# A change to a kernel

A Trainium2 kernel in raw Bass. Each change is traced through the code before it is run; then its result is given, and at the end why.

## The inputs

The reference program's inputs, by name, type and shape:

~~~text
x: float32 [8, 192, 64, 64]
L0_conv_w1: float32 [24, 192]
L0_conv_b1: float32 [24]
L0_conv_a1: float32 [1]
L0_conv_w2: float32 [24, 192]
L0_conv_b2: float32 [24]
L0_conv_a2: float32 [1]
L0_conv_wa: float32 [192, 192]
L0_conv_ba: float32 [192]
L0_conv_aa: float32 [1]
L1_conv_m0: float32 [192, 3, 1]
L1_conv_m1: float32 [192, 3, 3]
L1_conv_m2: float32 [192, 3, 3]
L1_conv_m3: float32 [192, 1, 3]
L1_conv_b0: float32 [192, 3, 1]
L1_conv_b1: float32 [192, 3, 1]
L1_conv_b2: float32 [192, 3, 1]
L1_conv_b3: float32 [192, 1, 1]
L1_conv_f0: float32 [192, 3, 1]
L1_conv_f1: float32 [192, 3, 1]
L1_conv_f2: float32 [192, 3, 1]
~~~

## The kernel

This version passes the check below. Parts that the changes do not touch are left out, as marked.

~~~python
from contextlib import ExitStack
import concourse.bass as bass
from concourse import mybir
ALU = mybir.AluOpType
ACT = mybir.ActivationFunctionType
F32 = mybir.dt.float32
F16 = mybir.dt.float16
AX_X = mybir.AxisListType.X
B, C, HW = 8, 192, 64 * 64
CR = C // 8
P = 128
HALF = C // 2
N = 512
BLOCKS = HW // N
NT = N // P
MT = HW // P
PAIRS = MT // 2
MAXES = NT * BLOCKS
SUB = 32
VW = C + 2
EPS = 1e-5
LN2 = 0.6931471805599453
ESHIFT = 14 * LN2
BIG = 4096.0
PER_STEP = 3
QK_BANKS = BLOCKS
V_BANKS = PAIRS
BANKS = QK_BANKS + V_BANKS
COL_B, COL_A, COL_AA, COL_M = range(4)
NCOLS = 4
STACK_DMAS = 5
CONST_DMAS = 10
G = 32
GROUPS = C // G
HID = 3
HR = HID * G
CHUNKS = 4
UN = CHUNKS * N
WCOLS = HR + HR + G
SC_SP0, SC_BL, SC_BU, SC_C1, SC_C2, SC_T1, SC_T2, SC_C3 = range(WCOLS, WCOLS + 8)
WROW = WCOLS + 8
UNITS = 2 * GROUPS
SLOTS = UNITS * CHUNKS
M0, M1, M2, M3 = 0, 3, 12, 21
M1C, M2C, M3C = 24, 27, 30
M0R, M1R, M2R = 31, 32, 35
NM = 38
F0O, F1O, F2O = 0, 1, 2
NF = 3
B0, B1, B2, B3, B0O, B1O, B2O = 0, 3, 6, 9, 10, 11, 12
NB = 13
SETUP_STEPS = 9 + 2
COEF_STEPS = 3 * 6 + 9 * 6 + 7
STAT_STEPS = 11
H2_SLOTS = 4
STATS_AT = 32
START = 1
MAX_STEPS = 6
FIRST_MAX = 2
FIRST_STEP = 4
FIRST_SPLIT = FIRST_MAX + MAXES // FIRST_STEP
def first_maxes(v):
    start = FIRST_STEP * (v - FIRST_MAX)
    return range(start, start + FIRST_STEP) if FIRST_MAX <= v < FIRST_SPLIT else ()
def program(nc, x, wqk, wv, cols, g6, eye, diag, mraw, fraw, braw, out):
    x_rows = x.rearrange("b c h w -> (b c) (h w)")
    out_rows = out.rearrange("b c h w -> (b c) (h w)")
    with ExitStack() as ctx:
        def sb(name, shape, dt=F32):
            return ctx.enter_context(nc.sbuf_tensor(name, shape, dt))
        def sem(name):
            return ctx.enter_context(nc.semaphore(name))
        x_sb = sb("x_sb", [HALF, 2, HW])
        xn = sb("xn", [HALF + 1, 2, HW])
        wqk_sb = sb("wqk_sb", [HALF, 2, P])
        wv_sb = sb("wv_sb", [HALF + 1, 2, C])
        cols_sb = sb("cols_sb", [P, NCOLS])
        ncols = sb("ncols", [P, NCOLS])
        g6_sb = sb("g6_sb", [HALF, HALF])
        eye_sb = sb("eye_sb", [P, P])
        eye16 = sb("eye16", [P, P], F16)
        diag_sb = sb("diag_sb", [P, G])
        stats = sb("stats", [HALF, 2, BLOCKS, 6])
        mv = sb("mv", [HALF, 2, 2])
        gmean = sb("gmean", [HALF, 2])
        gvar = sb("gvar", [HALF, 2])
        gstd = sb("gstd", [HALF, 2])
        rstd = sb("rstd", [HALF, 2])
        tmp_a = sb("tmp_a", [HALF, 2])
        tmp_b = sb("tmp_b", [HALF, 2])
        mxp = sb("mxp", [P, NT, BLOCKS])
        mx = sb("mx", [P, NT])
        negm = sb("negm", [P, NT])
        rest = sb("rest", [P, NT])
        mparts = sb("mparts", [P, 3, NT], F16)
        mrows = sb("mrows", [3 * NT, P], F16)
        rden = sb("rden", [P, NT])
        w_all = sb("w_all", [P, GROUPS, WROW])
        msp = sb("msp", [P, GROUPS, NM])
        fth = sb("fth", [P, GROUPS, NF])
        bra = sb("bra", [P, GROUPS, NB])
        sp_abs = sb("sp_abs", [P, GROUPS, NM])
        sp_e = sb("sp_e", [P, GROUPS, NM])
        sp_u = sb("sp_u", [P, GROUPS, NM])
        sp_l = sb("sp_l", [P, GROUPS, NM])
        coef = sb("coef", [P, GROUPS, HID])
        c1_all = sb("c1_all", [P, GROUPS, HID])
        c2_all = sb("c2_all", [P, GROUPS, HID])
        prod = sb("prod", [P, GROUPS])
        arena = sb("arena", [P, 30720])
        place = [0]
        def take(words):
            place[0] += words
            return arena[:, place[0] - words:place[0]]
# ... lines 115 to 126 left out
        x4 = take(2 * UN).rearrange("p (s n) -> p s n", s=2)
        t0 = take(2 * 2 * UN).rearrange("p (s d n) -> p s d n", s=2, d=2)
# ... lines 129 to 140 left out
        ps = ctx.enter_context(nc.psum_tensor("ps", [P, 8, N], F32))
        def own_banks(g):
            return 4 + 2 * (g % 2)
        consts_in = sem("consts_in")
        set_step = sem("set_step")
        coef_step = sem("coef_step")
        set_act = sem("set_act")
# ... lines 148 to 181 left out
        t0_ready = sem("t0_ready")
# ... lines 183 to 198 left out
        HALF_UNITS, THIRD_UNITS = UNITS // 2 * 16, UNITS // 3 * 16
        def settle(eng):
            eng.wait_ge(consts_in, CONST_DMAS * 16)
        block = ctx.enter_context(nc.Block())
        @block.sync
        def _(sp):
            for h in range(2):
                sp.dma_start(x_sb[:, h, :], x_rows[h * HALF:(h + 1) * HALF, :]).then_inc(x_in[h], 16)
            for dst, src in ((msp[:, :, :], mraw), (fth[:, :, :], fraw), (g6_sb[:, :], g6),
                             (wqk_sb[:, :, :], wqk.rearrange("(h p) n -> p h n", h=2)), (cols_sb[:, :], cols),
                             (wv_sb[0:HALF, :, :], wv[0:C, :].rearrange("(h p) n -> p h n", h=2)),
                             (wv_sb[HALF:HALF + 1, 1, :], wv[C:C + 1, :]),
                             (eye_sb[:, :], eye), (diag_sb[:, :], diag), (bra[:, :, :], braw)):
                sp.dma_start(dst, src).then_inc(consts_in, 16)
            def image(b, row, last):
                for j in range(0, BLOCKS, 2):
                    sp.wait_ge(qk_done, b * QK_BANKS + j + 2)
                    for stack, to, start, rows in ((kst, 0, 0, 2), (qst, 2, 2, 2), (kst, 2, 0, 2), (qst, 0, 3, 1),
                                                   (qst, 1, 2, 1)):
                        sp.dma_start(stack[to * SUB:(to + rows) * SUB, j * N:(j + 2) * N],
                                     kq[start * SUB:(start + rows) * SUB, j * N:(j + 2) * N]).then_inc(stacks_in, 16)
                sp.wait_ge(max_rows, b * BLOCKS + 1)
                sp.dma_start(qst[CR:CR + 3, 0:N].rearrange("r (t n) -> r t n", t=NT),
                             mrows[:, :]).then_inc(max_in, 16)
                with sp.Fori(1, BLOCKS) as j:
                    col = sp.compute_val(j * N)
                    sp.wait_ge(max_rows, b * BLOCKS + j + 1)
                    sp.dma_start(qst[CR:CR + 3, bass.ds(col, N)].rearrange("r (t n) -> r t n", t=NT),
                                 mrows[:, :]).then_inc(max_in, 16)
                for u in range(UNITS):
                    s, half = u % 2, u // (UNITS // 2)
                    c0 = (u // 2) * G - half * HALF
                    if u % (UNITS // 2) < 2:
                        sp.wait_ge(xn_ready, b * 8 + 5 + 2 * half + s)
                    if u >= 2:
                        tanh_read = sp.compute_val(b * (SLOTS // 2) + (u - 1) * CHUNKS // 2)
                        side_read = sp.compute_val(b * UNITS + u - 1)
                        settle(sp)
                        sp.wait_ge(t0_ready, tanh_read)
                        sp.wait_ge(x_side, side_read)
                    for k in range(4):
                        sp.dma_start(x4[k * G:(k + 1) * G, s, :], xn[c0:c0 + G, half, s * UN:(s + 1) * UN]
                                     ).then_inc(x4_in[s], 16)
                    if u >= 3:
                        store(b, row, u - 3)
                    load_x2(b, u)
                    if u == UNITS // 2 + 1 and not last:
                        next_x(b, row, 0)
                if not last:
                    next_x(b, row, 1)
                for u in range(UNITS - 3, UNITS):
                    store(b, row, u)
            def load_x2(b, u):
                s, half = u % 2, u // (UNITS // 2)
                c0 = (u // 2) * G - half * HALF
                for k in range(CHUNKS):
                    sp.dma_start(x2t[k * G:(k + 1) * G, u % 3, :],
                                 x_sb[c0:c0 + G, half, s * UN + k * N:s * UN + (k + 1) * N]
                                 ).then_inc(x2t_in[u % 3], 16)
            def next_x(b, row, h):
                come = sp.compute_val(b * THIRD_UNITS * CHUNKS + (h + 1) * THIRD_UNITS // 2 * CHUNKS)
                settle(sp)
                for s in range(3):
                    sp.wait_ge(x2t_in[s], come)
                sp.dma_start(x_sb[:, h, :], x_rows[bass.ds(row + (2 + h) * HALF, HALF), :]).then_inc(x_in[h], 16)
            def store(b, row, u):
                sp.wait_ge(res_ready, b * UNITS + u + 1)
                sp.dma_start(out_rows[bass.ds(row + (u // 2) * G, G), (u % 2) * UN:(u % 2 + 1) * UN]
                             .rearrange("c (k n) -> k c n", k=CHUNKS), res[:, u % 2, :]).then_inc(stored[u % 2], 16)
            with sp.Fori(0, B - 1) as b:
                image(b, sp.compute_val(b * C), False)
            image(B - 1, (B - 1) * C, True)
            for s in range(2):
                sp.wait_ge(stored[s], B * HALF_UNITS)
        @block.gpsimd
        def _(pool):
# ... lines 275 to 277 left out
            steps = [0]
            def setup(ins):
                steps[0] += 1
                ins.then_inc(coef_step, 1)
                pool.wait_ge(coef_step, steps[0])
            def mul_add(acc, start, factors):
                for n, (a, c) in enumerate(factors):
                    setup(pool.tensor_tensor(prod[:, :], a, c, ALU.mult))
                    setup(pool.tensor_tensor(acc, start if n == 0 else acc, prod[:, :], ALU.add))
            pool.wait_ge(set_gp, 1)
            pool.wait_ge(set_step, SETUP_STEPS)
            for i in range(HID):
                setup(pool.tensor_tensor(coef[0:HR, :, i], msp[0:HR, :, M1C + i], fth[0:HR, :, F0O], ALU.mult))
# ... lines 291 to 311 left out
            for g in range(GROUPS):
                for i in range(HID):
                    pool.tensor_scalar(w_all[:, g, i * G:(i + 1) * G], diag_sb[:, :], coef[:, g, i:i + 1], None,
                                       ALU.mult)
                    pool.tensor_scalar(w_all[0:HR, g, HR + i * G:HR + (i + 1) * G], diag_sb[0:HR, :],
                                       msp[0:HR, g, M2C + i:M2C + i + 1], None, ALU.mult)
                ins = pool.tensor_scalar(w_all[0:HR, g, 2 * HR:WCOLS], diag_sb[0:HR, :],
                                         msp[0:HR, g, M3C:M3C + 1], None, ALU.mult)
            ins.then_inc(set_gp, 1)
            with pool.Fori(0, B) as b:
                pool.memset(v_sb[:, :, C:VW], 1.0).then_inc(ones_col, 1)
                for n in range(V_BANKS):
                    pool.wait_ge(v_hi, b * V_BANKS + n + 1)
                    pool.tensor_tensor(v_sb[:, 2 * n:2 * n + 2, VW:VW + C],
                                       p_val[:, n % 2, 0:2 * C].rearrange("p (k n) -> p k n", k=2),
                                       v_sb[:, 2 * n:2 * n + 2, 0:C], ALU.subtract).then_inc(v_done, 1)
                def tail(u):
                    s = u % 2
                    pool.wait_ge(lu_ready, b * UNITS + u + 1)
                    if u >= 1:
                        pool.wait_ge(sign_ready, b * UNITS + u)
                    pool.tensor_tensor(lu_sum, lu[:, s, 0, :], lu[:, s, 1, :], ALU.add).then_inc(sum_ready, 1)
                    pool.wait_ge(sign_ready, b * UNITS + u + 1)
                    if u >= 1:
                        pool.wait_ge(sig_ready, b * UNITS + u)
                    pool.tensor_tensor(signed[:, 0, :], lu[:, s, 0, :], lu_sign, ALU.mult)
                    pool.tensor_tensor(signed[:, 1, :], lu[:, s, 1, :], lu_sign, ALU.mult).then_inc(signed_ready, 1)
                for u in range(UNITS):
                    tail(u)
        @block.scalar
        def _(act):
            act.wait_ge(consts_in, CONST_DMAS * 16)
            act.activation(fth[:, :, :], fth[:, :, :], ACT.Tanh).then_inc(set_act, 1)
            act.wait_ge(set_step, 1)
            act.activation(sp_e[:, :, :], sp_abs[:, :, :], ACT.Exp, scale=-1.0).then_inc(set_act, 1)
            act.wait_ge(set_step, 2)
            act.activation(sp_l[:, :, :], sp_u[:, :, :], ACT.Ln).then_inc(set_act, 1)
            act.wait_ge(set_step, SETUP_STEPS)
            def deviation(b, k):
                act.wait_ge(stat_step, b * 2 * STAT_STEPS + k * STAT_STEPS + 6)
                act.activation(gstd[:, :], gvar[:, :], ACT.Sqrt).then_inc(stat_std, 1)
            def image(b, last):
                for n in range(QK_BANKS):
                    act.wait_ge(proj_mm, b * BANKS + n + 1)
                    if n >= 2:
                        act.wait_ge(proj_val, b * BANKS + n - 1)
                    act.activation(p_pos[:, n % 2, :], ps[:, n % 4, :], ACT.Relu, bias=cols_sb[:, COL_B:COL_B + 1])
                    act.activation(p_neg[:, n % 2, :], ps[:, n % 4, :], ACT.Relu, bias=ncols[:, COL_B:COL_B + 1],
                                   scale=-1.0).then_inc(proj_act, 1)
                for v in range(V_BANKS + 1):
                    n = QK_BANKS + v
                    if v < V_BANKS:
                        act.wait_ge(proj_mm, b * BANKS + n + 1)
                        act.wait_ge(proj_val, b * BANKS + n - 1)
                        act.activation(p_pos[:, n % 2, 0:2 * C], ps[:, n % 4, 0:2 * C], ACT.Relu)
                        act.activation(p_neg[:, n % 2, 0:2 * C], ps[:, n % 4, 0:2 * C], ACT.Relu,
                                       scale=-1.0).then_inc(proj_act, 1)
                    if v >= 1:
                        act.wait_ge(proj_val, b * BANKS + n)
# ... lines 371 to 373 left out
                def exps(pairs, q):
                    sc = ps[:, 2 * (q % 2):2 * (q % 2) + 2, :]
                    act.wait_ge(scored, pairs + q + 1)
                    if q >= 4:
                        act.wait_ge(summed, pairs + q - 3)
                    act.activation(e_hi[:, q % 4, :].rearrange("p (k n) -> p k n", k=2), sc, ACT.Exp)
                    if q >= 2:
                        act.wait_ge(lo_ready, pairs + q - 1)
                    act.activation(e_32[:, q % 2, :].rearrange("p (k n) -> p k n", k=2), sc,
                                   ACT.Exp).then_inc(full_ready, 1)
                def normalise(b, j, slot):
                    act.wait_ge(den_ready, b * BLOCKS + j + 1)
                    act.wait_ge(out_turn, b * 2 * BLOCKS + 2 * j + START)
                    for t in range(NT):
                        ins = act.activation(o_sb[:, slot, t, :],
                                             ps[:, own_banks(slot) + t // 2, (t % 2) * 256:(t % 2) * 256 + C],
                                             ACT.Copy, scale=rden[:, t:t + 1])
                    ins.then_inc(out_norm, 1)
                def body(before, parity, first, last):
                    pairs = act.compute_val(b * BLOCKS * PAIRS + before * PAIRS)
                    for p in range(PAIRS):
                        if p == 0 and not first:
                            normalise(b, before, 1 - parity)
                        if p + 2 < PAIRS or not last:
                            exps(pairs, (0 if first else PAIRS) + p + 2)
                pairs0 = act.compute_val(b * BLOCKS * PAIRS)
                exps(pairs0, 0)
                exps(pairs0, 1)
                body(0, 0, True, False)
                with act.Fori(0, (BLOCKS - 2) // 2) as jj:
                    body(act.compute_val(jj * 2), 1, False, False)
                    body(act.compute_val(jj * 2 + 1), 0, False, False)
                body(BLOCKS - 2, 1, False, True)
                normalise(b, BLOCKS - 1, 1)
                deviation(b, 1)
                def first_tanh(c):
                    u, k = c // CHUNKS, c % CHUNKS
                    s, g = u % 2, u // 2
                    if k == 0:
                        act.wait_ge(x4_in[s], b * HALF_UNITS * 4 + 64 * (u // 2 + 1))
                        if u >= 2:
                            act.wait_ge(h1_mm, b * SLOTS + CHUNKS * (u - 1))
                    for d, col in ((0, SC_BL), (1, SC_BU)):
                        ins = act.activation(t0[0:HR, s, d, k * N:(k + 2) * N], x4[0:HR, s, k * N:(k + 2) * N],
                                             ACT.Tanh, bias=w_all[0:HR, g, col:col + 1],
                                             scale=w_all[0:HR, g, SC_SP0:SC_SP0 + 1])
                    ins.then_inc(t0_ready, 1)
                def tanh(c, dst, bank, col, before, after):
                    g = c // CHUNKS // 2
                    act.wait_ge(before, b * SLOTS + c + 1)
                    act.activation(dst[0:HR, c % 2, :, :], ps[0:HR, bank:bank + 2, :], ACT.Tanh,
                                   bias=w_all[0:HR, g, col:col + 1]).then_inc(after, 1)
                def logits(u):
                    act.wait_ge(h3_mm, b * UNITS + u + 1)
                    if u >= 2:
                        act.wait_ge(signed_ready, b * UNITS + u - 1)
                    act.activation(lu[:, u % 2, :, :], ps[:, 6:8, :], ACT.Identity,
                                   bias=w_all[:, u // 2, SC_C3:SC_C3 + 1]).then_inc(lu_ready, 1)
                def sign(u):
                    act.wait_ge(sum_ready, b * UNITS + u + 1)
                    if u >= 1:
                        act.wait_ge(signed_ready, b * UNITS + u)
                    act.activation(lu_sign, lu_sum, ACT.Sign).then_inc(sign_ready, 1)
                def sigmoid(u):
                    act.wait_ge(signed_ready, b * UNITS + u + 1)
                    if u >= 1:
                        act.wait_ge(dif_ready, b * UNITS + u)
                    act.activation(sig[:, :, :], signed[:, :, :], ACT.Sigmoid, scale=-1.0).then_inc(sig_ready, 1)
                act.wait_ge(coef_step, COEF_STEPS)
                first_tanh(0)
                for s in range(SLOTS + 6):
                    if s < SLOTS:
                        tanh(s, t1, 2 * (s % 3), SC_C1, h1_mm, t1_ready)
                    if 1 <= s <= SLOTS:
                        tanh(s - 1, t2, 2 * ((s - 1) % 3), SC_C2, h2_mm, t2_ready)
                    if s % 2 == 0 and s + 2 < SLOTS:
                        first_tanh(s + 2)
                    u = (s - 5) // CHUNKS
                    if s >= 5 and u < UNITS:
                        if (s - 5) % CHUNKS == 0:
                            logits(u)
                        if (s - 5) % CHUNKS == 1:
                            sign(u)
                        if (s - 5) % CHUNKS == 2:
                            if u == UNITS - 1 and not last:
                                deviation(act.compute_val(b + 1), 0)
                            sigmoid(u)
            deviation(0, 0)
            with act.Fori(0, B - 1) as b:
                image(b, False)
            image(B - 1, True)
        @block.vector
        def _(dve):
            steps = [0]
            def setup(ins):
                steps[0] += 1
                ins.then_inc(set_step, 1)
                dve.wait_ge(set_step, steps[0])
            dve.wait_ge(consts_in, CONST_DMAS * 16)
            setup(dve.scalar_tensor_tensor(sp_abs[:, :, :], msp[:, :, :], -1.0, msp[:, :, :], ALU.mult, ALU.max))
            dve.wait_ge(set_act, 2)
            setup(dve.tensor_scalar(sp_u[:, :, :], sp_e[:, :, :], 1.0, None, ALU.add))
            dve.wait_ge(set_act, 3)
            setup(dve.tensor_scalar(sp_abs[:, :, :], sp_u[:, :, :], 1.0, 1e-30, ALU.subtract, ALU.max))
            setup(dve.reciprocal(sp_abs[:, :, :], sp_abs[:, :, :]))
            setup(dve.tensor_tensor(sp_abs[:, :, :], sp_abs[:, :, :], sp_e[:, :, :], ALU.mult))
            setup(dve.tensor_tensor(sp_l[:, :, :], sp_l[:, :, :], sp_abs[:, :, :], ALU.mult))
            setup(dve.scalar_tensor_tensor(sp_u[:, :, :], sp_u[:, :, :], 1.0, sp_e[:, :, :], ALU.is_equal, ALU.mult))
            setup(dve.tensor_tensor(sp_l[:, :, :], sp_l[:, :, :], sp_u[:, :, :], ALU.add))
            setup(dve.scalar_tensor_tensor(msp[:, :, :], msp[:, :, :], 0.0, sp_l[:, :, :], ALU.max, ALU.add))
            setup(dve.tensor_scalar(ncols[:, :], cols_sb[:, :], -1.0, None, ALU.mult))
            setup(dve.tensor_copy(eye16[:, :], eye_sb[:, :]))
            assert steps[0] == SETUP_STEPS, steps[0]
            def groupnorm(b, k):
                base = dve.compute_val(b * 2 * STAT_STEPS + k * STAT_STEPS)
                n = [0]
                def step(ins):
                    n[0] += 1
                    ins.then_inc(stat_step, 1)
                    dve.wait_ge(stat_step, base + n[0])
                dve.bn_aggr(mv[:, 0, :], stats[:, 0, :, :])
                step(dve.bn_aggr(mv[:, 1, :], stats[:, 1, :, :]))
                dve.wait_ge(stat_mm, b * 4 + 2 * k + 1)
                step(dve.tensor_copy(gmean[:, :], ps[0:HALF, 0, 0:2]))
                step(dve.tensor_tensor(tmp_a[:, :], mv[:, :, 0], gmean[:, :], ALU.subtract))
                step(dve.tensor_tensor(tmp_b[:, :], tmp_a[:, :], tmp_a[:, :], ALU.mult))
                step(dve.tensor_tensor(tmp_a[:, :], tmp_b[:, :], mv[:, :, 1], ALU.add))
                dve.wait_ge(stat_mm, b * 4 + 2 * k + 2)
                step(dve.tensor_scalar(gvar[:, :], ps[0:HALF, 1, 0:2], EPS, None, ALU.add))
                dve.wait_ge(stat_std, b * 2 + k + 1)
                step(dve.reciprocal(rstd[:, :], gstd[:, :]))
                step(dve.tensor_tensor(tmp_a[:, :], rstd[:, :], rstd[:, :], ALU.mult))
                step(dve.tensor_tensor(tmp_b[:, :], tmp_a[:, :], gvar[:, :], ALU.mult))
                step(dve.tensor_scalar(tmp_a[:, :], tmp_b[:, :], -0.5, 1.5, ALU.mult, ALU.add))
                step(dve.tensor_tensor(rstd[:, :], rstd[:, :], tmp_a[:, :], ALU.mult))
                assert n[0] == STAT_STEPS
                for n in range(4):
                    h, c = (n % 2, n // 2) if k == 0 else (n // 2, n % 2)
                    dve.tensor_scalar(xn[0:HALF, h, c * UN:(c + 1) * UN], x_sb[:, h, c * UN:(c + 1) * UN],
                                      gmean[:, h:h + 1], rstd[:, h:h + 1], ALU.subtract, ALU.mult
                                      ).then_inc(xn_ready, 1)
            def statistics(b, h, j):
                if j == 0:
                    dve.wait_ge(x_in[h], b * 16 + 16)
                ins = dve.bn_stats(stats[:, h, j, :], x_sb[:, h, j * N:(j + 1) * N])
                if j == BLOCKS - 1:
                    ins.then_inc(x_stat, 1)
            def first_norm(b):
                stat_now = dve.compute_val(b * 2 + 2)
                settle(dve)
                dve.wait_ge(x_stat, stat_now)
                groupnorm(b, 0)
            def image(b, last):
                def reduce(base, m):
                    dve.wait_ge(max_mm, base + m + 1)
                    dve.tensor_reduce(mxp[:, m // BLOCKS, m % BLOCKS:m % BLOCKS + 1], ps[:, 4 + bank_of[0] + m % 2, :],
                                      AX_X, ALU.max).then_inc(max_red, 1)
                bank_of = [0]
                def split_max(g, base):
                    st = dve.compute_val(g * MAX_STEPS)
                    n = [0]
                    def step(ins):
                        n[0] += 1
                        ins.then_inc(max_step, 1)
                        dve.wait_ge(max_step, st + n[0])
# ... lines 539 to 546 left out
                def rows_out(g, bank, first=False):
                    dve.wait_ge(max_turn, g + 1)
                    if not first:
                        dve.wait_ge(max_in, g * 16)
                    dve.tensor_copy(mrows[:, :], ps[0:3 * NT, bank, 0:P // 2].bitcast(F16)).then_inc(max_rows, 1)
                blocks0 = dve.compute_val(b * BLOCKS)
                maxes0 = dve.compute_val(b * BLOCKS * MAXES)
                for n in range(BANKS):
# ... lines 555 to 563 left out
                    dve.scalar_tensor_tensor(p_val[:, s, 0:w], p_neg[:, s, 0:w], ncols[:, col:col + 1],
                                             p_pos[:, s, 0:w], ALU.mult, ALU.add).then_inc(proj_val, 1)
                    if v < 0:
                        dve.wait_ge(proj_val, b * BANKS + n + 1)
# ... lines 568 to 570 left out
                        dve.scalar_tensor_tensor(parts, parts, cols_sb[:, COL_M:COL_M + 1], p_val[:, s, :],
                                                 ALU.mult, ALU.add).then_inc(qk_done, 1)
                    else:
                        for m in first_maxes(v)[::2]:
                            dve.wait_ge(max_mm, maxes0 + m + 2)
                            dve.tensor_reduce(mxp[:, m // BLOCKS, m % BLOCKS:m % BLOCKS + 2],
                                              ps[:, 4 + m % 4:6 + m % 4, :], AX_X, ALU.max).then_inc(max_red, 2)
                        if v == FIRST_SPLIT:
                            split_max(blocks0, maxes0)
                        if v == FIRST_SPLIT + 1:
                            rows_out(blocks0, own_banks(0), True)
                def low(pairs, q):
                    dve.wait_ge(full_ready, pairs + q + 1)
                    dve.tensor_tensor(e_lo[:, q % 4, :], e_32[:, q % 2, :], e_hi[:, q % 4, :],
                                      ALU.subtract).then_inc(lo_ready, 1)
                def denominators(j, bank):
                    dve.wait_ge(summed, b * BLOCKS * PAIRS + j * PAIRS + PAIRS)
                    dve.wait_ge(out_norm, b * BLOCKS + j + START)
                    sums = ps[:, bank:bank + 2, :].rearrange("p k (t n) -> p k t n", t=2)
                    dve.reciprocal(rden[:, :].rearrange("p (k t) -> p k t", k=2), sums[:, :, :, C]
                                   ).then_inc(den_ready, 1)
                def add_half(j, col, h, bank):
                    dve.wait_ge(out_turn, b * 2 * BLOCKS + 2 * j + h + 1 + START)
                    xs = x_sb[:, h, bass.ds(col, N)]
                    dve.tensor_tensor(xs, ps[0:HALF, bank, :], xs, ALU.add).then_inc(x2_ready, 1)
                    dve.wait_ge(x2_ready, b * 2 * BLOCKS + 2 * j + h + 1 + START)
                    dve.bn_stats(stats[:, h, bass.ds(j, 1), :].rearrange("p a n -> p (a n)"), xs).then_inc(x2_stat, 1)
                def body(before, parity, first, last):
                    j = before + (0 if first else 1)
                    pairs = dve.compute_val(b * BLOCKS * PAIRS + j * PAIRS)
                    maxes = dve.compute_val(b * BLOCKS * MAXES + j * MAXES + MAXES)
                    nxt = dve.compute_val(b * BLOCKS + j + 1)
                    col = dve.compute_val(before * N)
                    free = own_banks(1 - parity)
                    bank_of[0] = free - 4
                    for p in range(PAIRS):
                        if p == 0 and not first:
                            denominators(before, free)
                        if p == 12 and not last:
                            rows_out(nxt, free)
                        if p + 1 < PAIRS or not last:
                            low(pairs, p + 1)
                        if not last:
                            for m in range(PER_STEP * p, min(PER_STEP * (p + 1), MAXES)):
                                reduce(maxes, m)
                            if p == 11:
                                split_max(nxt, maxes)
                        if not first and p in (13, 14):
                            add_half(before, col, p - 13, free + 1 - (p - 13))
# ... lines 620 to 630 left out
                groupnorm(b, 1)
                def gate(c, t, dst, slots, col, before, after):
                    bank = 2 * (c % 3)
                    dve.wait_ge(before, b * SLOTS + c + 1)
                    dve.scalar_tensor_tensor(dst[0:HR, c % slots, :, :], t[0:HR, c % 2, :, :],
                                             w_all[0:HR, c // CHUNKS // 2, col:col + 1], ps[0:HR, bank:bank + 2, :],
                                             ALU.mult, ALU.add).then_inc(after, 1)
                def result(u):
                    s = u % 2
                    dve.wait_ge(sig_ready, b * UNITS + u + 1)
                    if u >= 1:
                        dve.wait_ge(res_ready, b * UNITS + u)
                    dve.tensor_tensor(dif, sig[:, 1, :], sig[:, 0, :], ALU.subtract).then_inc(dif_ready, 1)
                    dve.wait_ge(dif_ready, b * UNITS + u + 1)
                    dve.scalar_tensor_tensor(dif, dif, -1.0, dif, ALU.mult, ALU.max).then_inc(size_ready, 1)
                    dve.wait_ge(size_ready, b * UNITS + u + 1)
                    dve.wait_ge(x2t_in[u % 3], b * THIRD_UNITS * CHUNKS + 16 * CHUNKS * (u // 3 + 1))
                    if u >= 2:
                        dve.wait_ge(stored[s], b * HALF_UNITS + 16 * (u // 2))
                    dve.scalar_tensor_tensor(res[:, s, :], dif, 1e-6, x2t[:, u % 3, :], ALU.max,
                                             ALU.add).then_inc(res_ready, 1)
                def side(u, d):
                    s = u % 2
                    if d == 0:
                        dve.wait_ge(x4_in[s], b * HALF_UNITS * 4 + 64 * (u // 2 + 1))
                        if u >= 2:
                            dve.wait_ge(h1_mm, b * SLOTS + CHUNKS * (u - 1))
                    ins = dve.tensor_scalar(t0[HR:P, s, d, :], x4[HR:P, s, :], 0.5, None,
                                            ALU.subtract if d == 0 else ALU.add)
                    if d == 1:
                        ins.then_inc(x_side, 1)
# ... lines 662 to 664 left out
                following = None if last else dve.compute_val(b + 1)
                for s in range(SLOTS + 1):
                    if s < SLOTS:
                        if s >= 2:
                            dve.wait_ge(h2_mm, b * SLOTS + s - 1)
                        gate(s, t1, h1, 2, SC_T1, t1_ready, h1_ready)
                    if 1 <= s <= SLOTS:
                        if s > H2_SLOTS:
                            dve.wait_ge(h3_mm, b * UNITS + (s - 1 - H2_SLOTS) // CHUNKS + 1)
                        gate(s - 1, t2, h2, H2_SLOTS, SC_T2, t2_ready, h2_ready)
                    if s % CHUNKS in (1, 2) and s // CHUNKS + 1 < UNITS:
                        side(s // CHUNKS + 1, s % CHUNKS - 1)
                    if s >= 8 and (s - 8) % CHUNKS == 0 and (s - 8) // CHUNKS < UNITS - 2:
                        result((s - 8) // CHUNKS)
                    if not last and STATS_AT <= s < STATS_AT + BLOCKS:
                        statistics(following, 0, s - STATS_AT)
                    if not last and s >= SLOTS - 3:
                        statistics(following, 1, s - SLOTS + 3)
                result(UNITS - 2)
                if not last:
                    for j in range(3 + 1, BLOCKS):
                        statistics(following, 1, j)
                    first_norm(following)
                result(UNITS - 1)
            for h in range(2):
                for j in range(BLOCKS):
                    statistics(0, h, j)
            first_norm(0)
            with dve.Fori(0, B - 1) as b:
                image(b, False)
            image(B - 1, True)
        @block.tensor
        def _(pe):
            pe.wait_ge(consts_in, CONST_DMAS * 16)
            pe.wait_ge(set_gp, 1)
            pe.wait_ge(set_step, SETUP_STEPS)
            def averages(b, k):
                pe.wait_ge(stat_step, b * 2 * STAT_STEPS + k * STAT_STEPS + 1)
                pe.matmul(ps[0:HALF, 0, 0:2], g6_sb[:, :], mv[:, :, 0], start=True, stop=True
                          ).then_inc(stat_mm, 1)
                pe.wait_ge(stat_step, b * 2 * STAT_STEPS + k * STAT_STEPS + 5)
                pe.matmul(ps[0:HALF, 1, 0:2], g6_sb[:, :], tmp_a[:, :], start=True, stop=True
                          ).then_inc(stat_mm, 1)
            def image(b, last):
                def bank_free(n):
                    if n >= 4:
                        pe.wait_ge(proj_act, b * BANKS + n - 3)
                for n in range(QK_BANKS):
                    bank_free(n)
                    if n in (0, QK_BANKS // 2):
                        pe.wait_ge(xn_ready, b * 8 + (2 if n == 0 else 4))
                    for h in range(2):
                        ins = pe.matmul(ps[:, n % 4, :], wqk_sb[:, h, :], xn[0:HALF, h, n * N:(n + 1) * N],
                                        start=(h == 0), stop=(h == 1))
                    ins.then_inc(proj_mm, 1)
                def max_tile(base, q_col, m, bank, evacuated):
                    if m >= 2:
                        pe.wait_ge(max_red, base + m - 1)
                    elif evacuated is not None:
                        pe.wait_ge(out_norm, evacuated + START)
                    pe.matmul(ps[:, bank + m % 2, :], qst[:, bass.ds(q_col + (m // BLOCKS) * P, P)],
                              kst[:, (m % BLOCKS) * N:(m % BLOCKS + 1) * N], start=True, stop=True
                              ).then_inc(max_mm, 1)
                def turn_max(g, bank):
                    pe.wait_ge(max_step, g * MAX_STEPS + MAX_STEPS)
                    pe.transpose(ps[0:3 * NT, bank, 0:P // 2].bitcast(F16), mparts[:, :, :]
                                 .rearrange("p r t -> p (r t)"), eye16[:, :]).then_inc(max_turn, 1)
                maxes0 = pe.compute_val(b * BLOCKS * MAXES)
                blocks0 = pe.compute_val(b * BLOCKS)
                def value_bank(v):
                    n = QK_BANKS + v
                    bank_free(n)
                    for k in range(2):
                        m = 2 * v + k
                        pe.matmul(ps[:, n % 4, k * C:(k + 1) * C], xn[0:HALF, 0, m * P:(m + 1) * P],
                                  wv_sb[0:HALF, 0, :], start=True, stop=False)
                        ins = pe.matmul(ps[:, n % 4, k * C:(k + 1) * C], xn[:, 1, m * P:(m + 1) * P],
                                        wv_sb[:, 1, :], start=False, stop=True)
                    ins.then_inc(proj_mm, 1)
# ... lines 744 to 758 left out
                def turn_out(slot, h, bank):
                    for t in range(NT):
                        ins = pe.transpose(ps[0:HALF, bank, t * P:(t + 1) * P],
                                           o_sb[:, slot, t, h * HALF:(h + 1) * HALF], eye_sb[:, :])
                    ins.then_inc(out_turn, 1)
                def scores(pairs, q_col, q):
                    for i in range(2):
                        m = (2 * q + i) % MT
                        ins = pe.matmul(ps[:, 2 * (q % 2) + i, :], kst[:, m * P:(m + 1) * P],
                                        qst[:, bass.ds(q_col, N)], start=True, stop=True)
                    ins.then_inc(scored, 1)
                def body(before, parity, first, last):
                    j = before + (0 if first else 1)
                    pairs = pe.compute_val(b * BLOCKS * PAIRS + j * PAIRS)
                    maxes = pe.compute_val(b * BLOCKS * MAXES + j * MAXES + MAXES)
                    blocks = pe.compute_val(b * BLOCKS + j)
                    q_col = pe.compute_val(j * N)
                    q_next = pe.compute_val(j * N + N)
                    mine, free = own_banks(parity), own_banks(1 - parity)
                    for p in range(PAIRS):
                        if p == 12 and not last:
                            turn_max(blocks + 1, free)
                        if p + 2 < PAIRS or not last:
                            pe.wait_ge(full_ready, pairs + p + 1)
                            if p + 2 == PAIRS:
                                pe.wait_ge(max_in, blocks * 16 + 32)
                            scores(pairs, q_col if p + 2 < PAIRS else q_next, p + 2)
                        pe.wait_ge(lo_ready, pairs + p + 1)
                        if p == 0 and first:
                            pe.wait_ge(v_done, b * V_BANKS + V_BANKS)
                            pe.wait_ge(ones_col, b + 1)
                        if p == 0 and not first:
                            pe.wait_ge(x2_ready, b * 2 * BLOCKS + 2 * before + START)
                        todo = list(range(PER_STEP * p, min(PER_STEP * (p + 1), MAXES))) if not last else []
                        spots = (5, 6, 7) if p == 0 else (2, 5, 7)
                        for i in range(2):
                            m = 2 * p + i
                            for t in range(NT):
                                eh = e_hi[:, p % 4, i * N + t * P:i * N + (t + 1) * P]
                                el = e_lo[:, p % 4, i * N + t * P:i * N + (t + 1) * P]
                                acc = ps[:, mine + t // 2, (t % 2) * 256:(t % 2) * 256 + C + 1]
                                pe.matmul(acc, eh, v_sb[:, m, 0:C + 1], start=(m == 0 and t % 2 == 0), stop=False,
                                          skip_group_check=True)
                                pe.matmul(acc[:, 0:C], eh, v_sb[:, m, VW:VW + C], start=False, stop=False,
                                          skip_group_check=True)
                                ins = pe.matmul(acc, el, v_sb[:, m, 0:C + 1], start=False, stop=(m == MT - 1),
                                                skip_group_check=True)
                                if i == 1 and t == NT - 1:
                                    ins.then_inc(summed, 1)
                                if i * NT + t in spots and todo:
                                    max_tile(maxes, q_next, todo.pop(0), free,
                                             None if first else blocks)
                        if not first and p in (12, 13):
                            if p == 12:
                                pe.wait_ge(out_norm, blocks + START)
                            elif not last:
                                pe.wait_ge(max_rows, blocks + 2)
                            turn_out(1 - parity, p - 12, free + 1 - (p - 12))
# ... lines 817 to 821 left out
                body(0, 0, True, False)
                with pe.Fori(0, (BLOCKS - 2) // 2) as jj:
                    body(pe.compute_val(jj * 2), 1, False, False)
                    body(pe.compute_val(jj * 2 + 1), 0, False, False)
                body(BLOCKS - 2, 1, False, True)
                pe.wait_ge(out_norm, b * BLOCKS + BLOCKS + START)
                pe.wait_ge(x2_ready, b * 2 * BLOCKS + 2 * BLOCKS - 2 + START)
                for h in range(2):
                    turn_out(1, h, own_banks(0) + 1 - h)
                averages(b, 1)
                pe.wait_ge(set_gp, 2)
                for s in range(SLOTS + 2):
                    if s < SLOTS:
                        u, k = s // CHUNKS, s % CHUNKS
                        if k % 2 == 0:
                            pe.wait_ge(t0_ready, b * (SLOTS // 2) + s // 2 + 1)
                        if k == 0:
                            pe.wait_ge(x_side, b * UNITS + u + 1)
                        if s >= 3:
                            pe.wait_ge(h2_ready, b * SLOTS + s - 2)
                        for d in range(2):
                            ins = pe.matmul(ps[0:HR, 2 * (s % 3) + d, :], w_all[:, u // 2, 0:HR],
                                            t0[:, u % 2, d, k * N:(k + 1) * N], start=True, stop=True)
                        ins.then_inc(h1_mm, 1)
                    if 1 <= s <= SLOTS:
                        c = s - 1
                        pe.wait_ge(h1_ready, b * SLOTS + c + 1)
                        for d in range(2):
                            ins = pe.matmul(ps[0:HR, 2 * (c % 3) + d, :], w_all[0:HR, c // CHUNKS // 2, HR:2 * HR],
                                            h1[0:HR, c % 2, d, :], start=True, stop=True)
                        ins.then_inc(h2_mm, 1)
                    if s >= CHUNKS + 1 and (s - 1) % CHUNKS == 0:
                        u = (s - 1) // CHUNKS - 1
                        pe.wait_ge(h2_ready, b * SLOTS + CHUNKS * (u + 1))
                        if u >= 1:
                            pe.wait_ge(lu_ready, b * UNITS + u)
                        for d in range(2):
                            for k in range(CHUNKS):
                                ins = pe.matmul(ps[k * G:(k + 1) * G, 6 + d, :],
                                                w_all[0:HR, u // 2, 2 * HR:WCOLS],
                                                h2[0:HR, (CHUNKS * u + k) % H2_SLOTS, d, :], start=True, stop=True)
                        ins.then_inc(h3_mm, 1)
                if not last:
# ... lines 865 to 869 left out
def layout(inputs):
# ... lines 871 to 885 left out
    diag = np.tile(np.eye(G, dtype=f), (4, 1))
    def rows(of):
        parts = [of(min(j, HID - 1)).reshape(GROUPS, G, -1).transpose(1, 0, 2) for j in range(4)]
        return np.ascontiguousarray(np.concatenate(parts, 0))
# ... lines 890 to 899 left out
def kernel(**inputs):
    import concourse.bacc as bacc
    from concourse.bass_utils import run_bass_kernel_spmd
    nc = bacc.Bacc("TRN2", target_bir_lowering=False, num_devices=1)
    arrays = layout(inputs)
    args = [nc.dram_tensor(f"{name}_dram", a.shape, mybir.dt.from_np(a.dtype), kind="ExternalInput").ap()
            for name, a in arrays.items()]
    out = nc.dram_tensor("out_dram", arrays["x"].shape, F32, kind="ExternalOutput").ap()
    program(nc, *args, out)
    r = run_bass_kernel_spmd(nc, [{f"{name}_dram": a for name, a in arrays.items()}], core_ids=[0])
    return r.results[0]["out_dram"]
~~~

## The check

Each version is built for the chip and then run in the instruction-level simulator with its race detector on. The run must end, and the outputs must be finite and agree with the reference within bounds. A version can fail by a data race, a semaphore race, a deadlock, NaN or inf, wrong values, a read of memory that it has not written, or a refusal by the build. The simulator fills memory that was never written with NaN and refuses most reads of bytes that still belong to an earlier tile.

## Change 1, to the kernel above

~~~diff
--- before.py
+++ after.py
@@ -22,7 +22,7 @@
 LN2 = 0.6931471805599453
 ESHIFT = 14 * LN2
 BIG = 4096.0
-PER_STEP = 3
+PER_STEP = 4
 QK_BANKS = BLOCKS
 V_BANKS = PAIRS
 BANKS = QK_BANKS + V_BANKS
@@ -53,6 +53,7 @@
 COEF_STEPS = 3 * 6 + 9 * 6 + 7
 STAT_STEPS = 11
 H2_SLOTS = 4
+TANH_LEAD = 4
 STATS_AT = 32
 START = 1
 MAX_STEPS = 6
@@ -231,7 +232,7 @@
                     if u % (UNITS // 2) < 2:
                         sp.wait_ge(xn_ready, b * 8 + 5 + 2 * half + s)
                     if u >= 2:
-                        tanh_read = sp.compute_val(b * (SLOTS // 2) + (u - 1) * CHUNKS // 2)
+                        tanh_read = sp.compute_val(b * SLOTS + (u - 1) * CHUNKS)
                         side_read = sp.compute_val(b * UNITS + u - 1)
                         settle(sp)
                         sp.wait_ge(t0_ready, tanh_read)
@@ -406,18 +407,17 @@
                 body(BLOCKS - 2, 1, False, True)
                 normalise(b, BLOCKS - 1, 1)
                 deviation(b, 1)
-                def first_tanh(c):
+                def first_tanh(c, d):
                     u, k = c // CHUNKS, c % CHUNKS
                     s, g = u % 2, u // 2
-                    if k == 0:
+                    if k == 0 and d == 0:
                         act.wait_ge(x4_in[s], b * HALF_UNITS * 4 + 64 * (u // 2 + 1))
                         if u >= 2:
                             act.wait_ge(h1_mm, b * SLOTS + CHUNKS * (u - 1))
-                    for d, col in ((0, SC_BL), (1, SC_BU)):
-                        ins = act.activation(t0[0:HR, s, d, k * N:(k + 2) * N], x4[0:HR, s, k * N:(k + 2) * N],
-                                             ACT.Tanh, bias=w_all[0:HR, g, col:col + 1],
-                                             scale=w_all[0:HR, g, SC_SP0:SC_SP0 + 1])
-                    ins.then_inc(t0_ready, 1)
+                    col = SC_BL if d == 0 else SC_BU
+                    act.activation(t0[0:HR, s, d, k * N:(k + 2) * N], x4[0:HR, s, k * N:(k + 2) * N],
+                                   ACT.Tanh, bias=w_all[0:HR, g, col:col + 1],
+                                   scale=w_all[0:HR, g, SC_SP0:SC_SP0 + 1]).then_inc(t0_ready, 1)
                 def tanh(c, dst, bank, col, before, after):
                     g = c // CHUNKS // 2
                     act.wait_ge(before, b * SLOTS + c + 1)
@@ -440,14 +440,16 @@
                         act.wait_ge(dif_ready, b * UNITS + u)
                     act.activation(sig[:, :, :], signed[:, :, :], ACT.Sigmoid, scale=-1.0).then_inc(sig_ready, 1)
                 act.wait_ge(coef_step, COEF_STEPS)
-                first_tanh(0)
+                for c in range(0, TANH_LEAD, 2):
+                    for d in range(2):
+                        first_tanh(c, d)
                 for s in range(SLOTS + 6):
                     if s < SLOTS:
                         tanh(s, t1, 2 * (s % 3), SC_C1, h1_mm, t1_ready)
                     if 1 <= s <= SLOTS:
                         tanh(s - 1, t2, 2 * ((s - 1) % 3), SC_C2, h2_mm, t2_ready)
-                    if s % 2 == 0 and s + 2 < SLOTS:
-                        first_tanh(s + 2)
+                    if s - s % 2 + TANH_LEAD < SLOTS:
+                        first_tanh(s - s % 2 + TANH_LEAD, s % 2)
                     u = (s - 5) // CHUNKS
                     if s >= 5 and u < UNITS:
                         if (s - 5) % CHUNKS == 0:
@@ -834,7 +836,7 @@
                     if s < SLOTS:
                         u, k = s // CHUNKS, s % CHUNKS
                         if k % 2 == 0:
-                            pe.wait_ge(t0_ready, b * (SLOTS // 2) + s // 2 + 1)
+                            pe.wait_ge(t0_ready, b * SLOTS + s + 2)
                         if k == 0:
                             pe.wait_ge(x_side, b * UNITS + u + 1)
                         if s >= 3:
~~~

### Trace

1. Hunks in order.
- `PER_STEP = 4`: tiles per pair step in PE `todo` and DVE `reduce`; touches `max_mm`, `max_red`, `max_step`, `mxp`, banks `free`, `free + 1`.
- `TANH_LEAD = 4`: new constant.
- SP `tanh_read = b * SLOTS + (u - 1) * CHUNKS`: `t0_ready` wait before `x4` is refilled.
- `first_tanh(c, d)`: one activation and one `t0_ready` increment per call; waits only at `k == 0 and d == 0`; touches `x4`, `t0`, `x4_in`, `h1_mm`.
- Prologue: calls for c = 0, 2 and d = 0, 1.
- ACT loop: `first_tanh(s - s % 2 + TANH_LEAD, s % 2)`.
- PE wait `t0_ready >= b * SLOTS + s + 2`.

2. Constants: BLOCKS = 8, NT = 4, PAIRS = 16, MAXES = 32, UNITS = 12, SLOTS = 48.

3. `PER_STEP` on PE. `todo = list(range(PER_STEP * p, min(PER_STEP * (p + 1), MAXES)))`, with `spots = (5, 6, 7) if p == 0 else (2, 5, 7)`. A tile is issued only by `if i * NT + t in spots and todo: max_tile(..., todo.pop(0), ...)`. The index `i * NT + t` runs 0 to 7, so there are three spots per p, and `todo` is rebuilt at each p.
- With 3: p = 0..9 issue 3 each, p = 10 issues 30 and 31, which gives 32 = MAXES.
- With 4: p = 0 lists 0, 1, 2, 3 and issues 0, 1, 2. p = 1 lists 4..7 and issues 4, 5, 6. p = 7 lists 28..31 and issues 28, 29, 30. From p = 8 the list is empty.

Tiles 3, 7, ..., 31 are never issued. `max_mm` gains 24 per block where the wait values assume 32.

4. DVE side. `for m in range(PER_STEP * p, min(PER_STEP * (p + 1), MAXES)): reduce(maxes, m)` runs all four m at each p. `reduce` waits `max_mm >= base + m + 1`, then increments `max_red` by 1. For b = 0 and `body(0, 0, True, False)`, j = 0 and `maxes = 32`. The printed first-block reduce adds 2 to `max_red` for 16 values of m, giving 32, and its last wait is `max_mm >= 32`. At p = 0 DVE waits for `max_mm` 33, 34, 35, 36. PE's p = 0 tiles bring it to 35. The wait for 36, in `reduce(…, 3)`, can only be met by PE's next tile, m = 4.

5. Can tile 4 issue? `max_tile` has `if m >= 2: pe.wait_ge(max_red, base + m - 1)`, so tile 4 needs `max_red >= 35`. Reduces 0, 1 and 2 give 35, so this wait is met. PE must first pass the head of p = 1. `pe.wait_ge(lo_ready, pairs + p + 1)` needs 2, and DVE's `low(pairs, p + 1)` at p = 0 comes before its reduces, so it is met, given `low(…, 0)` in the left-out lines. `full_ready >= 2` comes from the two leading `exps`. Tile 4 issues at spot 2, and `max_mm` = 36.

6. What reduce 3 then reads: `ps[:, 4 + bank_of[0] + m % 2, :]`. With parity 0, `free = own_banks(1) = 6`, so m = 3 reads bank 7. Tile 4 wrote bank 6. Bank 7 still holds tile 1, whose completion was seen at `max_mm` 34. So `mxp[:, 0, 3]` gets the maximum of tile 1, which is a wrong value. Is it also a race with tile 5, which writes bank 7? Tile 5 waits `max_red >= 36`, the increment of reduce 3, so the write follows the read. `max_red` becomes 36.

7. DVE at p = 1: `low(pairs, 2)` waits `full_ready >= 3`. `exps(pairs, 2)` needs `scored >= 3`, issued by PE at p = 0, and `lo_ready >= 1`, so it is met. Reduce 4 waits `max_mm >= 37`. Tile 5 passes its wait of 36 and gives 37. Reduce 4 reads bank 6, which holds tile 4.

8. Tile 6 writes bank 6 and waits `max_red >= 32 + 5 = 37`, which reduce 4 supplies, so that write is ordered too. `max_mm` = 38. Reduce 5 waits 38, reads bank 7 (tile 5), and `max_red` = 38. Reduce 6 waits `max_mm >= 39`. No unordered bank access has appeared up to here.

9. The next tile is m = 8, at spot 2 of p = 2. The head of p = 2 needs `full_ready >= 3` and `lo_ready >= 3`, both met in step 7. PE issues `scores` and the accumulating matmuls up to index 2, then `max_tile` with m = 8 waits `max_red >= 32 + 7 = 39`. `max_red` is 38, and its next increment is reduce 6. Reduce 6 waits `max_mm >= 39`, whose next increment is tile 8. Each engine waits on the other. The printed increments of `max_mm` and `max_red` are in `max_tile`, `reduce` and the earlier first-block reduce. The cycle therefore closes in image 0, block 0, on every schedule.

10. Semaphore race before that point? `max_mm` is incremented only by PE matmuls, which the Trainium skill, "TensorE: Matmul & The Clock Gate", states complete in program order. `max_red` has DVE alone as its source. Each wait value maps to one increment, for the `max_mm` waits from reduce 3 on the wrong one, but not an ambiguous one.

11. `split_max` and part of `image` are left out. The cycle in step 9 lies in printed lines and forms before `p == 11`.

12. The tanh part, never reached but checked. Calls run (0,0), (0,1), (2,0), (2,1), then s = 0..43 give c = 4..46, for 4 + 44 = 48 increments per image. Call (c, d) is number c + d + 1. PE at even s waits s + 2, which is call (s, 1): s = 0 needs 2, s = 46 needs 48. That matches.

13. SP at unit u waits `(u - 1) * 4`. For u = 2 this is 4, the last read of unit 0 in `x4[:, 0, :]`, call (2,1). For u = 11 it is 40, call (38,1) of unit 9. The refill follows the reads.

14. The `h1_mm` wait now comes earlier. For u = 2, call (8,0) stands at s = 4 and waits `h1_mm >= 4`. `tanh(4, …)` has just waited for `h1_mm >= 5`, so it is already met, and `t0` slot 0 is free of unit 0's matmuls. Calls with d = 1 or k = 2 come later in the same queue, behind that wait. `x4_in` for u = 2 needs `t0_ready >= 4` and `x_side >= 1`, both earlier. Later units sit behind `store(b, row, u - 3)` in the SP queue, so loading u + 1 needs `res_ready` for u − 3. For unit 4 at ACT s = 12 that is `result(0)` at DVE s = 8, which needs `sigmoid(0)` at ACT s = 7, and that is earlier. No new operand types or memory appear.

15. Weighing. The tanh rework counts close. The stale maximum in `mxp` from step 6 is finite and never reaches an output, because the run does not end. The reads in steps 6 to 8 are ordered by `max_red` and `max_mm`. The certain fault is the PE and DVE cycle at tile 8 and reduce 6, caused by four listed tiles for three `spots`. The forecast is a deadlock in the first attention block.

Verdict before the run: it deadlocks (chance of passing: 2 in 100).

### Result

The version deadlocked.

~~~text
DeadlockException: Deadlock detected!
simulate(): machine quiescent with 29 timeline(s) still parked — deadlock:
  core 0 I-1245: parked on SemWait { wait: SyncWait { sync_type: semaphore, id: 127, ant_name: Some("scored"), wait_mode: sem_ge_reg, wait_value: None, wait_reg: Some("Activation_tmp_1242") }, receive_overhead_ns: 4 }
  core 0 I-12825: parked on SemWait { wait: SyncWait { sync_type: semaphore, id: 125, ant_name: Some("max_rows"), wait_mode: sem_ge_reg, wait_value: None, wait_reg: Some("SP_tmp_118") }, receive_overhead_ns: 0 }
  core 0 I-3645: parked on SemWait { wait: SyncWait { sync_type: semaphore, id: 121, ant_name: Some("max_mm"), wait_mode: sem_ge_reg, wait_value: None, wait_reg: Some("DVE_tmp_3642") }, receive_overhead_ns: 7 }
  core 0 I-7022: parked on SemWait { wait: SyncWait { sync_type: semaphore, id: 122, ant_name: Some("max_red"), wait_mode: sem_ge_reg, wait_value: None, wait_reg: Some("PE_tmp_7019") }, receive_overhead_ns: 29 }
[cut]
~~~

## Trying a fix

Step 9 found it: `max_mm` under `DVE_tmp_3642` is reduce 6 waiting for 39, and `max_red` under `PE_tmp_7019` is tile 8 waiting for 39. `scored` (Activation) and `max_rows` (SP) wait downstream. The message prints no values and is cut. `PER_STEP = 4` needs four `spots`.

~~~diff
--- before.py
+++ after.py
@@ -793,5 +793,5 @@
                             pe.wait_ge(x2_ready, b * 2 * BLOCKS + 2 * before + START)
                         todo = list(range(PER_STEP * p, min(PER_STEP * (p + 1), MAXES))) if not last else []
-                        spots = (5, 6, 7) if p == 0 else (2, 5, 7)
+                        spots = (4, 5, 6, 7) if p == 0 else (1, 3, 5, 7)
                         for i in range(2):
                             m = 2 * p + i
~~~

Both tuples now hold `PER_STEP` entries, so p = 0..7 issue tiles 0 to 31, matching the reduces. Each tile m still waits for reduce m - 2, and tile 0 still waits for `out_norm`. `split_max` at p = 11 and `turn_max` at p = 12 remain later. The risk is the tanh rework, which the first run never reached; its counts of 48 calls per image and its `x4` refill order close, but left-out lines stay unseen. Chance of passing: 90 in 100.

The patched version passed the check.

The pass confirms that four `spots` for four listed tiles cure the deadlock, and that the tanh rework runs with it, though no run tested that rework alone; the patched version was not run on a chip. Nothing of the change is given up, and no wait is added. The forecast's "tile 0 still waits for `out_norm`" leaves out the first body, where `None if first else blocks` skips that wait.

## Why change 1 failed

The deciding rule comes from the code: the tiles that `todo` lists at one p must not outnumber that p's `spots`, because the list is rebuilt at the next p and what is left over is dropped. Before the change, three per step matched three spots. A chip would hang too (not run): the Trainium skill, "Debugging Trainium Hangs", names unsatisfiable semaphore waits as a cause of hangs.

The trace in hindsight. Step 3 found the cause and step 9 decided the outcome; both hold. Step 4's base of 32 rested on first-block PE tiles in left-out lines, and step 5 on a left-out `low` for q = 0; the message is consistent with both. The stale maximum of step 6 is shown by no run, and in the patched version each reduce again meets its own tile. The failing run did not reach the tanh part. The patched version keeps that part whole and passed, which agrees with the counts of steps 12 to 14 without testing them alone.

To carry over. When a per-step count such as `PER_STEP` is changed, check that the producer's fixed issue points (`spots`) can still issue every listed item. Then run the producer's and the consumer's semaphore counts side by side until they meet or block.
